# A change to a kernel

A Trainium2 kernel in raw Bass. Each change is traced through the code before it is run; then its result is given, and at the end why.

## The inputs

From the reference program:

~~~python
kernel_name = 'mk_adaln_d4_jaxref_r8_15a42c'
~~~

The reference program's inputs, by name, type and shape:

~~~text
L0_attn_x: float32 [16, 256, 256]
L0_attn_log_decay: float32 [16]
L0_attn_Wq: float32 [256, 256]
L0_attn_Wk: float32 [256, 256]
L0_attn_Wv: float32 [256, 256]
L0_attn_Wo: float32 [256, 256]
L0_attn_Wg1: float32 [256, 16]
L0_attn_Wg2: float32 [16, 256]
L0_attn_norm_w: float32 [256]
L0_ffn_lut: float32 [16]
L0_ffn_gate_idx: int32 [688, 256]
L0_ffn_up_idx: int32 [688, 256]
L0_ffn_down_idx: int32 [256, 688]
L0_c: float32 [16, 256]
L0_wmod: float32 [256, 1536]
L1_attn_Wq: float32 [256, 256]
L1_attn_Wk: float32 [256, 256]
L1_attn_Wv: float32 [256, 256]
L1_attn_Wo: float32 [256, 256]
L1_attn_lq1: float32 [8]
L1_attn_lk1: float32 [8]
L1_attn_lq2: float32 [8]
L1_attn_lk2: float32 [8]
L1_ffn_gate_w: float32 [8, 256]
L1_ffn_expert_w: float32 [8, 256, 256]
L1_ffn_expert_b: float32 [8, 256]
L1_c: float32 [16, 256]
L1_wmod: float32 [256, 1536]
L2_attn_B: float32 [128, 256]
L2_attn_C: float32 [256, 128]
L2_attn_D: float32 [256]
L2_ffn_weight: float32 [256, 256]
L2_ffn_lora_A: float32 [8, 16, 256]
L2_ffn_lora_B: float32 [8, 256, 16]
L2_ffn_router_w: float32 [8, 256]
L2_c: float32 [16, 256]
L2_wmod: float32 [256, 1536]
L3_attn_w_qkv: float32 [256, 768]
L3_attn_w_out: float32 [256, 256]
L3_attn_decay_param: float32 [16]
L3_ffn_select_weight: float32 [8, 256, 8]
L3_ffn_select_mean_diff: float32 [8, 256]
L3_ffn_imp_center: float32 [8]
L3_ffn_imp_slope: float32 [8]
L3_ffn_lora_update: float32 [8, 256, 8]
L3_ffn_lora_degen: float32 [8, 256, 8]
L3_ffn_bias_w: float32 [8, 256]
L3_ffn_debias_w: float32 [8, 256]
L3_c: float32 [16, 256]
L3_wmod: float32 [256, 1536]
~~~

## The kernel

This version passes the check below. Parts that the changes do not touch are left out, as marked.

~~~python
import math
from contextlib import ExitStack
import numpy as np
import concourse.bass as bass
from concourse import mybir
F32 = mybir.dt.float32
F32R = mybir.dt.float32r
BF16 = mybir.dt.bfloat16
I32 = mybir.dt.int32
ALU = mybir.AluOpType
ACT = mybir.ActivationFunctionType
AX = mybir.AxisListType
P = 128
B = 16
T = 256
TT = T // P
D = 256
KH = D // P
LAYERS = 4
SECTIONS = 6
LN_EPS = 1e-5
HEADS = 16
HD = D // HEADS
INTER = 688
FT = -(-INTER // P)
LUT = 16
# ... lines 27 to 30 left out
E = 8
NS = 64
LORA_SCALE = 2.0
PHASES = ["L0_attn", "L0_ffn", "L1_attn", "L1_ffn", "L2_attn", "L2_ffn", "L3_attn", "L3_ffn"]
class Idx:
    def __init__(self, reg, off):
        self.reg, self.off = reg, off
    def __add__(self, k):
        return Idx(self.reg, self.off + k)
    def __sub__(self, k):
        return Idx(self.reg, self.off - k)
    @property
    def n(self):
        return self.off if self.reg is None else self.reg + self.off
    @property
    def par(self):
        return self.off % 2
    @property
    def ok(self):
        return self.reg is not None or 0 <= self.off < B
class Sig:
    def __init__(self, sem, base, per):
        self.sem, self.base, self.per = sem, base, per
# ... lines 54 to 68 left out
        self.bias_ps, self.clip, self.den_ps, self.e, self.ed = \
# ... lines 70 to 79 left out
        self.n_ps, self.num, self.o, self.oT, self.og = \
# ... lines 81 to 110 left out
def layout(**inputs):
# ... lines 112 to 118 left out
    ident = np.eye(P, dtype=f)
# ... lines 120 to 157 left out
    rows = lambda w: w.transpose(1, 0, 2).reshape(D, NS)
# ... lines 159 to 171 left out
def build(nc, ins, y_out, first=0, last=8):
    ctx = ExitStack()
    with ctx:
        def sem(name):
            return ctx.enter_context(nc.semaphore(name))
        taken = {}
        def sb(name, shape, dt=F32, stack=ctx):
            taken[stack] = taken.get(stack, 0) + math.prod(shape[1:]) * (2 if dt == BF16 else 4)
            return stack.enter_context(nc.sbuf_tensor(name, shape, dt))
# ... lines 181 to 206 left out
        sigs = []
        for p in range(first, last):
            per = {n: 1 for n in common} | per_phase.get(PHASES[p], {})
            sigs.append(Signals(lambda n: Sig(sems[n], base[n], per.get(n, 0))))
            for n, k in per.items():
                base[n] += B * k
        def ga_loaded(pl, b):
            v = 16 * (B // 2) * pl + 16 * (b.off // 2 + 1)
            return ga_in[b.par], v if b.reg is None else b.reg * 8 + v
# ... lines 216 to 226 stand in the diff
        scT = sb("scT", [P, LAYERS, KH, B])
        modT = sb("modT", [P, 2 * LAYERS, 2, KH, B])
        hT = [sb(f"hT{i}", [P, KH, T]) for i in range(2)]
        xn = [sb(f"xn{i}", [P, TT, D]) for i in range(2)]
# ... lines 231 to 239 left out
        rank = sb("rank", [P, TT, E])
# ... lines 241 to 247 left out
        y_sb = [sb(f"y_sb{i}", [P, TT, D]) for i in range(2)]
        ga_dram = nc.dram_tensor("ga_dram", (2 * LAYERS, B, D), F32, kind="Internal").ap()
        PS = ctx.enter_context(nc.psum_tensor("PS", [P, 8, 512], F32))
        half_set = sem("half_set")
        setup = {n: sem("set_" + n) for n in ("exp", "wo", "decay", "pads", "dexp", "dsum", "ddec",
                                                    "we_hi", "we_lo", "lut_step", "f_ps", "f_step", "f_set", "a_zero", "a_wo", "a_dot", "a_exp", "a_lam",
                                                    "a_pad", "a_one")}
        wbuf = lambda n, shape, k=2, dt=F32: [sb(f"{n}{i}", shape, dt, work) for i in range(k)]
        work = ExitStack()
        we_lo = sb("we_lo", [P, KH, E, D], F32, work)
        work.close()
        work = ExitStack()
# ... lines 260 to 264 left out
        work = ExitStack()
# ... lines 266 to 271 left out
        work = ExitStack()
# ... lines 273 to 283 left out
        l3_mx, l3_ht, l3_oms = wbuf("l3_mx", [NS + E, T]), wbuf("l3_ht", [P, TT, D]), wbuf("l3_oms", [P, TT])
        l3_n, l3_z, l3_zz = sb("l3_n", [E, T], F32, work), sb("l3_z", [E, T], F32, work), sb("l3_zz", [NS + E, T], F32, work)
        l3_ez, l3_ee, l3_y1 = sb("l3_ez", [P, TT, E], F32, work), sb("l3_ee", [P, TT, E], F32, work), sb("l3_y1", [P, TT, D], F32, work)
        work.close()
        lut_lo = sb("lut_lo", [P, 2 * KH * INTER + FT * D])
        l2_dd_set = sem("l2_dd_set")
# ... lines 290 to 298 stand in the diff
        l2_b = sb("l2_b", [P, KH, P], F32, work)
        l2_c = sb("l2_c", [P, D], F32, work)
        l2_d = sb("l2_d", [P, KH], F32, work)
        l2_dd = sb("l2_dd", [P, KH, P], F32, work)
        l2_st = [sb(f"l2_st{i}", [P, T], F32, work) for i in range(2)]
        work.close()
        work = ExitStack()
        SLICE = (2 * KH * INTER + FT * D) // B
        l0_idx = sb("l0_idx", [P, B, SLICE], I32, work)
# ... lines 308 to 313 stand in the diff
        l0_wg2 = sb("l0_wg2", [HD, D], F32, work)
        l0_ld = sb("l0_ld", [P, HEADS], F32, work)
        l0_nw = sb("l0_nw", [P, KH], F32, work)
        l0_age = sb("l0_age", [P, T], F32, work)
        causal = sb("causal", [P, T], F32, work)
        l0_side = sb("l0_side", [P, 2], F32, work)
        l0_decay = sb("l0_decay", [P, HEADS, T], F32, work)
        l0_lut = sb("l0_lut", [P, LUT], F32, work)
        l0_step = sb("l0_step", [P, LUT // 2], F32, work)
        qT, kT = wbuf("l0_qT", [P, KH, 2, T]), wbuf("l0_kT", [P, KH, T])
# ... lines 324 to 332 stand in the diff
        l1_w = {n: sb("l1_w" + n, [P, KH, D], F32, work) for n in "qkvo"}
        lam_v, lam_p, lam = sb("lam_v", [P, 2, 2, 8], F32, work), sb("lam_p", [P, 2, 8], F32, work), sb("lam", [P, 3], F32, work)
        ident_b = sb("ident_b", [P, P], BF16, work)
        later4 = sb("later4", [P, 4, P], BF16, work)
        earlier4 = sb("earlier4", [P, 4, P], BF16, work)
        QS, KS = wbuf("QS", [P, 16, 2, T], 2, BF16), wbuf("KS", [P, 16, T], 2, BF16)
        l1_vpad, mparts = wbuf("l1_vpad", [P, TT, HEADS, 32]), wbuf("mparts", [P, TT, P], 2, BF16)
        qk32, qk_rest = sb("qk32", [P, 2, KH * T], F32, work), sb("qk_rest", [P, 2, KH * T], F32, work)
        qk_parts = wbuf("qk_parts", [P, 3, 2, KH * T], 2, BF16)
        negmax = wbuf("negmax", [P, TT, 32])
        m_rest = sb("m_rest", [P, TT, 16], F32, work)
        maxT = wbuf("maxT", [48, T], 2, BF16)
        pw = [wbuf(f"pw{i}_", [P, 2, T]) for i in range(2)]
        pz = wbuf("pz", [P, 4, P])
# ... lines 347 to 354 left out
        before = taken[work] + 9 * 1024 - here
        work = ExitStack()
        sb("before", [P, before // 4], F32, work)
# ... lines 358 to 362 left out
        work = ExitStack()
# ... lines 364 to 367 left out
        work = ExitStack()
# ... lines 369 to 381 left out
        qk_dram = nc.dram_tensor("qk_dram", (2, 3, 2, KH, P, T), BF16, kind="Internal").ap()
# ... lines 383 to 389 left out
        def ln_stats(dve, pl, s, b):
            if pl == 0:
                if b.reg is None and b.off < 4:
                    dve.wait_ge(x_in[0], 16)
                else:
                    dve.wait_ge(x_in[1], 16)
            else:
                dve.wait_ge(*sigs[pl - 1].x(b))
# ... lines 398 to 405 left out
        def ln_rstd(pool, pl, s, b):
# ... lines 407 to 409 left out
            pool.tensor_tensor(rs[b.par][:, :], mv[b.par][:, :, 1], eps[:, 0:TT], ALU.add).then_inc(s.rstd_raw.sem, 1)
            pool.wait_ge(*s.rstd_raw(b))
            pool.tensor_tensor(rs[b.par][:, :], rs[b.par][:, :], half[:, 0:TT], ALU.pow).then_inc(s.rstd.sem, 1)
        def ln_apply(dve, pl, s, b):
# ... lines 414 to 420 left out
        def ln_transpose(pe, pl, s, b):
# ... lines 422 to 429 left out
        def modulate(act, pl, s, b):
            sub = first + pl
# ... lines 432 to 450 left out
        def add_to_x(pool, pl, s, b):
            pool.wait_ge(*s.y(b))
            pool.tensor_tensor(xb(b), xb(b), y_sb[b.par][:, :, :], ALU.add).then_inc(s.x.sem, 1)
        def psum_free(pe, pl):
            if pl > 0:
                pe.wait_ge(*sigs[pl - 1].y(Idx(None, B - 1)))
            elif first > 0:
                mod_done(pe)
        def memory_free(eng, pl):
            if pl > 0:
                if first + pl == 1:
                    eng.wait_ge(*sigs[pl - 1].x(Idx(None, B - 1)))
            elif first > 0:
                mod_done(eng)
        def mod_done(eng):
            eng.wait_ge(ga_scr, 16 * LAYERS)
            eng.wait_ge(mod_sems["col"], LAYERS)
        begun = {}
        depth = lambda step, pl: (2 if step in (ln_stats, ln_rstd) else 1) + (1 if first + pl == 2 else 0)
        def ahead(step, eng, pl, i, k):
            b = i + k
            if b.reg is not None or b.off < B:
                if b.ok and (b.reg is not None or b.off >= begun.get((step, pl), 0)):
                    step(eng, pl, sigs[pl], b)
            elif i.off < B and pl + 1 < len(sigs) and b.off - B < depth(step, pl + 1):
# ... lines 476 to 542 stand in the diff
            return PS[0:rows, i, :]
# ... lines 544 to 553 stand in the diff
                        last_ = pe.matmul(bank(bk)[:, m * T:(m + 1) * T], l0_w[n][:, kh, m * P:(m + 1) * P],
                                          hT[b.par][:, kh, :], start=kh == 0, stop=kh == 1)
                last_.then_inc(done.sem, 1)
            def project_q(b):
                pe.wait_ge(*s.h(b))
# ... lines 559 to 564 stand in the diff
                elif (b - 1).ok:
                    pe.wait_ge(*s.kg(b - 1))
                project_T(b, "k", 2, s.k_ps)
            def project_v(b):
# ... lines 569 to 574 left out
            def project_g1(b):
                pe.wait_ge(*s.k(b))
                for kh in range(KH):
                    last_ = pe.matmul(PS[0:HD, 2, 0:T], l0_wg1[:, kh, :], hT[b.par][:, kh, :], start=kh == 0, stop=kh == 1)
# ... lines 579 to 604 left out
            def values(b, m):
                pe.wait_ge(*s.prob(b, 8 * m + 8))
                if m == 0:
                    pe.wait_ge(*s.v(b))
                    if (b - 1).ok:
                        pe.wait_ge(*s.oT(b - 1))
# ... lines 611 to 618 left out
            def by_token(b, i):
                pe.wait_ge(*s.oT(b))
# ... lines 621 to 644 left out
            def slot(i):
# ... lines 646 to 665 left out
                ahead(ln_transpose, pe, pl, i, 1)
# ... lines 667 to 669 left out
                    values(c, 1)
                if i.ok:
                    project_gate(i)
                if d.ok:
# ... lines 674 to 686 stand in the diff
                    act.wait_ge(*s.picked(b - 1))
                for j in range(LUT // 2):
                    last_ = act.activation(l0_tree[:, j, :], l0_bits[:, 0, :], ACT.Identity, bias=l0_lut[:, 2 * j:2 * j + 1],
                                           scale=l0_step[:, j:j + 1])
                last_.then_inc(s.leaf.sem, 1)
            def slot(i):
                c, d = i - 1, i - 2
                if i.ok:
# ... lines 695 to 697 left out
                    for side in range(2):
                        last_ = act.activation(qT[i.par][:, :, side, :], bank(1).rearrange("p (m t) -> p m t", m=KH), ACT.Silu,
                                               scale=l0_side[:, side:side + 1])
# ... lines 701 to 703 left out
                if i.ok:
# ... lines 705 to 714 left out
                    act.activation(g1T[i.par][:, :], PS[0:HD, 2, 0:T], ACT.Copy).then_inc(s.kg.sem, 1)
                ahead(modulate, act, pl, i, 1)
                if d.ok:
# ... lines 718 to 720 left out
                    act.activation(ogT_sb[:, :, :].rearrange("p k t -> p (k t)"), bank(2), ACT.Copy).then_inc(s.ogT.sem, 1)
                if c.ok:
# ... lines 723 to 725 left out
                    act.activation(oT[:, :, :].rearrange("p m t -> p (m t)"), bank(7), ACT.Copy).then_inc(s.oT.sem, 1)
# ... lines 727 to 737 left out
        def l0a_vector(dve, pl, s):
            memory_free(dve, pl)
            dve.wait_ge(w_in[0], 16 * len(weights[0]))
            for m in range(KH):
                last_ = dve.tensor_scalar(l0_wo_n[:, m, :], l0_w["o"][:, m, :], l0_nw[:, m:m + 1], HD ** 0.5, ALU.mult, ALU.mult)
            last_.then_inc(setup["wo"], 1)
# ... lines 744 to 752 left out
            def choose(b, level):
# ... lines 754 to 759 left out
                both = l0_tree[:, :, :].rearrange("p (j a k) n -> p j a k n", a=2, k=1 << level - 1)
                dve.copy_predicated(both[:, :, 0, 0, :], l0_bits[:, level, :].unsqueeze(1).broadcast_to([P, n, SLICE]),
                                    both[:, :, 1, 0, :]).then_inc(s.tree.sem, 1)
            def chosen_hi(b):
                dve.wait_ge(*s.tree(b, 3))
                if not (b - 1).ok:
                    dve.wait_ge(M["ga"], LAYERS)
                split_hi(dve, lut_slice(lut_hi, b), l0_tree[:, 0, :]).then_inc(s.pick.sem, 1)
            def decayed(b, jobs):
                for j in jobs:
# ... lines 770 to 774 left out
                    if first_:
                        dve.tensor_tensor(prob_a[m][:, r, :, :], bank(3 + j % 4).rearrange("p (a t) -> p a t", a=2),
                                          l0_decay[:, h:h + 2, :], ALU.mult).then_inc(s.prob.sem, 1)
                    else:
                        dve.tensor_tensor(prob_b[m][:, r, :, :], bank(3 + j % 4)[:, 0:2 * P].rearrange("p (a t) -> p a t", a=2),
                                          l0_decay[:, h:h + 2, 0:P], ALU.mult).then_inc(s.prob.sem, 1)
            def slot(i):
                c, d = i - 1, i - 2
                if d.ok:
# ... lines 784 to 788 left out
                    dve.scalar_tensor_tensor(u_sb[:, :, :].rearrange("p t d -> p (t d)"),
                                             gate[d.par][:, :, :].rearrange("p t d -> p (t d)"), 1.0, bank(2),
                                             ALU.add, ALU.mult).then_inc(s.u.sem, 1)
# ... lines 792 to 797 left out
                ahead(ln_apply, dve, pl, i, 1)
                if c.ok:
                    choose(c, 1)
                    decayed(c, range(8, 12))
                    choose(c, 2)
# ... lines 803 to 812 stand in the diff
                if i.ok:
                    bits(i)
                if d.ok:
                    dve.wait_ge(*s.y_ps(d))
                    gated(dve, pl, s, d, bank(2).rearrange("p (t d) -> p t d", t=TT))
            def mean_square(b):
# ... lines 819 to 821 left out
                dve.tensor_reduce(ms_sb[:, :], sq_sb[:, :, :].rearrange("p t (h e) -> p (t h) e", e=HD), AX.X, ALU.add)\
                   .then_inc(s.ms.sem, 1)
            slots(dve, slot, -2, LOOP0, B + 1)
        def lut_slice(to, b):
            return to[:, :].rearrange("p (b n) -> p b n", b=B)[:, bass.ds(b.n, 1), :].rearrange("p a n -> p (a n)")
        def l0a_pool(pool, pl, s):
# ... lines 828 to 832 left out
            def group_norm(b):
                pool.wait_ge(*s.ms(b))
                pool.tensor_tensor(ms_sb[:, :], ms_sb[:, :], eps_sum[:, 0:TT * HEADS], ALU.add).then_inc(s.rn_raw.sem, 1)
                pool.wait_ge(*s.rn_raw(b))
                pool.tensor_tensor(ms_sb[:, :], ms_sb[:, :], half[:, 0:TT * HEADS], ALU.pow).then_inc(s.rn.sem, 1)
# ... lines 838 to 840 left out
                pool.tensor_tensor(og_sb[:, :, :].rearrange("p t (h e) -> p (t h) e", e=HD),
                                   u_sb[:, :, :].rearrange("p t (h e) -> p (t h) e", e=HD),
                                   ms_sb[:, :].unsqueeze(2).broadcast_to([P, TT * HEADS, HD]), ALU.mult).then_inc(s.og.sem, 1)
# ... lines 844 to 866 left out
        def l0f_tensor(pe, pl, s):
            psum_free(pe, pl)
            pe.wait_ge(*sigs[pl - 1].picked(Idx(None, B - 1)))
# ... lines 870 to 903 left out
        def l0f_wait_gu(eng, s, b, m):
            if m == FT - 1:
                eng.wait_ge(*s.hfree(b))
            else:
                eng.wait_ge(*s.gate_ps(b, m + 1))
        def l0f_scalar(act, pl, s):
            memory_free(act, pl)
            def slot(i):
                if i.ok:
                    for m in range(FT):
# ... lines 914 to 919 left out
                        act.activation(act_sb[m % 3][0:r, :], PS[0:r, 1 + m % 3, 0:T], ACT.Silu).then_inc(s.gate.sem, 1)
# ... lines 921 to 982 left out
        def l3a_tensor(pe, pl, s):
            psum_free(pe, pl)
            pe.wait_ge(w_in[6], 16 * len(weights[6]))
# ... lines 986 to 994 left out
            def denominators(b):
                pe.wait_ge(*s.qs(b))
                if (b - 1).ok:
                    pe.wait_ge(*s.clip(b - 1))
                for t in range(TT):
                    for m in range(KH):
                        at = t * HEADS + m * (P // HD)
# ... lines 1002 to 1037 left out
        def l3a_scalar(act, pl, s):
            memory_free(act, pl)
            act.wait_ge(w_in[6], 16 * len(weights[6]))
# ... lines 1041 to 1047 left out
            def widen(b):
# ... lines 1049 to 1051 left out
                act.activation(l3_wide[:, :, :].rearrange("p t (h e) -> p (t h) e", e=HD),
                               l3_den[:, :, :].rearrange("p t h -> p (t h)").unsqueeze(2).broadcast_to([P, TT * HEADS, HD]),
                               ACT.Copy).then_inc(s.wide.sem, 1)
            def slot(i):
                if i.ok:
# ... lines 1057 to 1061 left out
                    act.activation(l3_v[:, :], bank(3), ACT.Copy).then_inc(s.v.sem, 1)
# ... lines 1063 to 1066 left out
        def l3a_vector(dve, pl, s):
            memory_free(dve, pl)
            def features(i, n, done, ready):
# ... lines 1070 to 1073 left out
                dve.scalar_tensor_tensor(l3_qk[n][:, :, :].rearrange("p k t -> p (k t)"), l3_e[n][:, :], 1.0, l3_r[n][:, :],
                                         ALU.min, ALU.add).then_inc(done.sem, 1)
            def over_den(b):
# ... lines 1077 to 1080 left out
                dve.tensor_scalar(den, bank(6)[:, 0:TT * HEADS], EPS_DEN, None, ALU.max).then_inc(s.clip.sem, 1)
                dve.wait_ge(*s.clip(b))
# ... lines 1083 to 1111 left out
            dve.wait_ge(w_in[6], 16 * len(weights[6]))
            dve.wait_ge(setup["dexp"], 1)
            dve.tensor_scalar(l3_dec[:, :], l3_dec[:, :], 1.0, None, ALU.add).then_inc(setup["dsum"], 1)
# ... lines 1115 to 1159 left out
        def route(dve, pl, s, b):
            n = [0]
            def link(ins):
                n[0] += 1
                ins.then_inc(s.rt.sem, 1)
# ... lines 1165 to 1180 left out
            dve.tensor_tensor(rt_g[b.par][:, :, :], rt_o[:, 0], rt_o[:, 1], ALU.add).then_inc(s.g.sem, 1)
# ... lines 1182 to 1194 left out
        def gates_T_copy(act, pl, s, b, bk):
            act.wait_ge(*s.gT_ps(b))
            act.activation(rt_gT[:, :], PS[0:E, bk, 0:T], ACT.Copy).then_inc(s.gT.sem, 1)
        def l1f_tensor(pe, pl, s):
            psum_free(pe, pl)
            pe.wait_ge(w_in[3], 16 * len(weights[3]))
# ... lines 1201 to 1235 left out
        def l1f_scalar(act, pl, s):
            memory_free(act, pl)
            def slot(i):
                b = i
                if b.ok:
# ... lines 1241 to 1244 left out
                    act.activation(l1_acc[b.par][:, :, :].rearrange("p t d -> p (t d)"), bank(7), ACT.Copy).then_inc(s.acc0.sem, 1)
# ... lines 1246 to 1249 left out
        def l1f_vector(dve, pl, s):
            memory_free(dve, pl)
            dve.wait_ge(w_in[3], 16 * len(weights[3]))
            if pl:
                dve.wait_ge(*sigs[pl - 1].x(Idx(None, B - 1)))
# ... lines 1255 to 1262 left out
            def slot(i):
# ... lines 1264 to 1266 left out
                if b.ok:
                    n = 0
                    for q in range(4):
                        for e in range(2):
                            for t in range(TT):
# ... lines 1272 to 1282 left out
                                dve.scalar_tensor_tensor(l1_acc[b.par][:, t, :], bank(1 + (2 * q + t) % 4)[:, e * D:(e + 1) * D],
                                                         rt_g[b.par][:, t, x_:x_ + 1], l1_acc[b.par][:, t, :],
                                                         ALU.mult, ALU.add).then_inc(s.acc.sem, 1)
# ... lines 1286 to 1313 left out
        def l2f_tensor(pe, pl, s):
            psum_free(pe, pl)
            pe.wait_ge(w_in[5], 16 * len(weights[5]))
# ... lines 1317 to 1472 left out
        def l3f_vector(dve, pl, s):
# ... lines 1474 to 1489 left out
            def slot(i):
                ahead(ln_apply, dve, pl, i, 1)
                if (i - 1).ok:
# ... lines 1493 to 1498 left out
                    dve.tensor_tensor(l3_n[:, :], l3_n[:, :], PS[0:E, 3, 0:T], ALU.mult).then_inc(s.zr.sem, 1)
# ... lines 1500 to 1510 left out
                if (i - 2).ok:
# ... lines 1512 to 1515 left out
                    dve.tensor_tensor(l3_zz[:, :], PS[0:NS + E, 7, 0:T], l3_mx[b.par][:, :], ALU.mult).then_inc(s.zz.sem, 1)
                if (i - 1).ok:
                    b = i - 1
                    n = [0]
                    def link(ins):
                        n[0] += 1
                        ins.then_inc(s.tk.sem, 1)
# ... lines 1523 to 1527 left out
                    dve.tensor_scalar(l3_oms[b.par][:, :], rt_m[:, 0, :], -1.0, 1.0, ALU.mult, ALU.add).then_inc(s.oms.sem, 1)
                    dve.tensor_tensor(rt_g[b.par][:, :, :], rt_o[:, 0], rt_m[:, 0, :].unsqueeze(2).broadcast_to([P, TT, E]),
                                      ALU.mult).then_inc(s.g.sem, 1)
                if (i - 2).ok:
# ... lines 1532 to 1535 left out
                    for t in range(TT):
                        dve.scalar_tensor_tensor(l3_y1[:, t, :], l3_ht[b.par][:, t, :], l3_oms[b.par][:, t:t + 1],
                                                 bank(4)[:, t * D:(t + 1) * D], ALU.mult, ALU.add).then_inc(s.y1.sem, 1)
# ... lines 1539 to 1557 left out
        def l1a_tensor(pe, pl, s):
            psum_free(pe, pl)
            pe.wait_ge(w_in[2], 16 * len(weights[2]))
# ... lines 1561 to 1614 left out
            def max_T(b, half_):
                pe.wait_ge(*s.mparts(b, half_ + 1))
                pe.wait_ge(*s.max(b, 12 * half_ + 10))
                to = PS[:, 1, :].bitcast(BF16)
# ... lines 1619 to 1648 left out
            def values(b, gg):
                pe.wait_ge(*s.prob(b, 3 * gg + 3))
                if gg:
                    pe.wait_ge(*s.oT(b, gg))
                elif (b - 1).ok:
                    pe.wait_ge(*s.oT(b - 1))
                at = gg % 2 * T
# ... lines 1656 to 1664 left out
            def by_token(b):
                pe.wait_ge(*s.oT(b))
# ... lines 1667 to 1728 left out
        def l1a_scalar(act, pl, s):
# ... lines 1730 to 1732 left out
            def copy_maxT(b, half_):
# ... lines 1734 to 1736 left out
                act.activation(maxT[half_][:, :], PS[0:48, 1, :].bitcast(BF16)[:, 0:T], ACT.Copy).then_inc(s.mT.sem, 1)
            def exps(b, gg):
                for n in range(3):
# ... lines 1740 to 1745 left out
                    to = pw[gg % 2][n][:, :, :] if n < 2 else pz[gg % 2][:, :, :]
                    act.activation(to.rearrange("p a n -> p (a n)"), bank(4 + n), ACT.Exp).then_inc(s.prob.sem, 1)
            def copy_oT(b, gg):
# ... lines 1749 to 1751 left out
                act.activation(l1_oT[:, gg, :], bank(7)[:, gg % 2 * T:(gg % 2 + 1) * T], ACT.Copy).then_inc(s.oT.sem, 1)
            def slot(i):
                if (i + 1).ok:
                    for n, ps, done, scale in ((1, s.k_ps, s.k, 1.0), (0, s.q_ps, s.q, QK_SCALE)):
# ... lines 1756 to 1761 left out
                        act.activation(qk_parts[(i + 1).par][:, 0, n, :], bank(3 - n), ACT.Copy, scale=scale).then_inc(done.sem, 1)
# ... lines 1763 to 1771 left out
                if (i + 1).ok:
                    act.wait_ge(*s.hfree(i + 1))
                    act.activation(l1_vpad[(i + 1).par][:, :, :, 0:HD].rearrange("p t h e -> p (t h) e"),
                                   bank(2).rearrange("p (t e) -> p t e", e=HD), ACT.Copy).then_inc(s.v.sem, 1)
# ... lines 1776 to 1781 left out
                if (i - 1).ok:
                    act.wait_ge(*s.ogT_ps(i - 1))
                    act.activation(l1_ogT[:, :, :].rearrange("p k t -> p (k t)"), bank(4), ACT.Copy).then_inc(s.ogT.sem, 1)
# ... lines 1785 to 1788 left out
        def l1a_vector(dve, pl, s):
            memory_free(dve, pl)
            dve.wait_ge(w_in[2], 16 * len(weights[2]))
# ... lines 1792 to 1795 left out
            dve.tensor_reduce(lam[:, 0:2], lam_p[:, :, :], AX.X, ALU.add).then_inc(setup["a_dot"], 1)
# ... lines 1797 to 1800 left out
            def maxima(b, gg):
                for n in range(3):
                    dve.wait_ge(*s.max_ps(b, 3 * gg + n + 1))
                    if n == 0:
                        to, src = negmax[b.par][:, 0, 4 * gg:4 * gg + 4], bank(1).rearrange("p (j k) -> p j k", j=4)
                    else:
                        h = 4 * gg + 2 * (n - 1)
                        to, src = negmax[b.par][:, 1, h:h + 2], bank(1 + n).rearrange("p (j k) -> p j k", j=2)
                    dve.tensor_reduce(to, src, AX.X, ALU.max, negate=True).then_inc(s.max.sem, 1)
            def by_token(b):
                for n in range(4):
# ... lines 1812 to 1817 left out
                    dve.tensor_tensor(l1_t[:, qt, 16 * gh:16 * gh + 16, :], o[:, :, 0:HD],
                                      rl_.unsqueeze(2).broadcast_to([P, 16, HD]), ALU.mult).then_inc(s.u.sem, 1)
# ... lines 1820 to 1824 left out
            def slot(i):
                ahead(ln_stats, dve, pl, i, 3)
                for k in range(8):
# ... lines 1828 to 1833 left out
                    if (i - 1).ok:
# ... lines 1835 to 1837 left out
                        if k == 5:
                            dve.wait_ge(*s.sq(b))
                            dve.tensor_reduce(l1_ms[:, :], l1_sq[:, :, :], AX.X, ALU.add).then_inc(s.ms.sem, 1)
# ... lines 1841 to 1865 left out
        def l1a_pool(pool, pl, s):
# ... lines 1867 to 1870 left out
            def split_qk(b):
# ... lines 1872 to 1875 left out
                pool.tensor_tensor(qk_parts[b.par][:, 1, :, :], qk_rest[:, :, :], zero[:, :].unsqueeze(1).broadcast_to([P, 2, KH * T]), ALU.add).then_inc(s.split.sem, 1)
# ... lines 1877 to 1879 left out
            def split_max(b, half_):
# ... lines 1881 to 1889 left out
                pool.tensor_tensor(part(0), m, nil, ALU.add).then_inc(s.msplit.sem, 1)
# ... lines 1891 to 1893 left out
                pool.tensor_tensor(part(1), rest, nil, ALU.add).then_inc(s.msplit.sem, 1)
                pool.wait_ge(*s.msplit(b, 3 * half_ + 3))
                pool.tensor_tensor(part(2), rest, part(1), ALU.subtract).then_inc(s.mparts.sem, 1)
            def slot(i):
# ... lines 1898 to 1902 left out
                if (i - 1).ok:
# ... lines 1904 to 1907 left out
                    pool.tensor_tensor(l1_ms[:, :], l1_ms[:, :], eps_sum1[:, 0:TT * HEADS], ALU.add).then_inc(s.rn_raw.sem, 1)
                    pool.wait_ge(*s.rn_raw(b))
                    pool.tensor_tensor(l1_ms[:, :], l1_ms[:, :], half[:, 0:TT * HEADS], ALU.pow).then_inc(s.rn.sem, 1)
# ... lines 1911 to 1922 left out
        def l1a_stack_sync(sp, pl, s, i):
# ... lines 1924 to 1929 left out
            for pr in range(2):
                for c, terms in ((0, Q_TERMS), (1, K_TERMS)):
                    for n, part in enumerate(terms):
                        src = qk_dram[i.par, part, c].rearrange("m (g r d) t -> r d (m g) t", g=8, r=2)[pr]
                        r0 = 64 * pr + 8 * n
                        to = QS[i.par][r0:r0 + 8, :, pr, :] if c == 0 else KS[i.par][r0:r0 + 8, :, :]
                        sp.dma_start(to, src).then_inc(stack_in[i.par], 16)
                r0 = 64 * pr + M_ROW
                sp.dma_start(QS[i.par][r0:r0 + 3, :, pr, :], ins["no_max"]).then_inc(stack_in[i.par], 16)
# ... lines 1939 to 1949 left out
        def l2a_tensor(pe, pl, s):
            psum_free(pe, pl)
            pe.wait_ge(w_in[4], 48)
# ... lines 1953 to 1975 left out
        def l2a_scalar(act, pl, s):
            memory_free(act, pl)
            def slot(i):
                if i.ok:
# ... lines 1980 to 1982 left out
                    act.activation(l2_st[i.par][:, :], PS[:, 1, 0:T], ACT.Tanh).then_inc(s.state.sem, 1)
                ahead(modulate, act, pl, i, 1)
            slots(act, slot, -1, (2, 14), B - 1)
        def l2a_vector(dve, pl, s):
            memory_free(dve, pl)
            dve.wait_ge(w_in[4], 48)
# ... lines 1989 to 1991 left out
            def slot(i):
                ahead(ln_stats, dve, pl, i, 2)
                ahead(ln_apply, dve, pl, i, 1)
                if i.ok:
                    dve.wait_ge(*s.hfree(i))
                    gated(dve, pl, s, i, PS[:, 2 + i.par, :].rearrange("p (t d) -> p t d", t=TT))
            slots(dve, slot, -2, (2, 14), B - 1)
        def plain_pool(pool, pl, s):
            memory_free(pool, pl)
            def slot(i):
                ahead(ln_rstd, pool, pl, i, 2)
                if (i - 1).ok:
                    add_to_x(pool, pl, s, i - 1)
            slots(pool, slot, -2, (4, 14), B)
        tensor_of = {0: l0a_tensor, 1: l0f_tensor, 2: l1a_tensor, 3: l1f_tensor, 5: l2f_tensor, 7: l3f_tensor, 6: l3a_tensor, 4: l2a_tensor}
# ... lines 2007 to 2020 stand in the diff
                (earlier4[:, :, :], ins["earlier4"])],
            3: [(l1_we[:, :, :, :], ins["l1_we"]), (l1_gw[:, :, :], ins["l1_gw"]), (l1_eb[:, :], ins["l1_eb"])],
            5: [(l2_la[:, :, :], ins["l2_la"]), (l2_w[:, :, :], ins["l2_w"]), (l2_rw[:, :, :], ins["l2_rw"]),
                (l2_lb[:, :], ins["l2_lb"]), (l2_sel[:, :], ins["l2_sel"])],
            7: [(l3_sw[:, :, :], ins["l3_sw"]), (l3_up[:, :, :], ins["l3_up"]), (l3_md[:, :, :], ins["l3_md"]),
                (l3_db[:, :, :], ins["l3_db"]), (l3_mdr[:, :], ins["l3_mdr"]), (l3_cs[:, :], ins["l3_cs"]), (l3_dg[:, :], ins["l3_dg"]),
                (l3_blk[:, :], ins["l3_blk"]), (l3_own[:, :], ins["l3_own"]), (l3_e72[:, :], ins["l3_e72"]),
                (l3_tail[:, :], ins["l3_tail"]), (l3_one[:, :], ins["l3_one"])],
            6: [(l3_wqkv[:, :, :], ins["l3_wqkv"]), (l3_wo[:, :, :], ins["l3_wo"]), (l3_head[:, :], ins["l3_head"]),
                (l3_dec[:, :], ins["l3_dec"])],
            4: [(l2_b[:, :, :], ins["l2_b"]), (l2_c[:, :], ins["l2_c"]), (l2_d[:, :], ins["l2_d"])]}
        @block.sync
# ... lines 2033 to 2041 stand in the diff
            mod_sync(sp)
            if first:
# ... lines 2044 to 2049 stand in the diff
                pl = p - first
                def slot(i):
                    if i.ok:
                        gate_load(sp, pl, sigs[pl], i)
                    if i.reg is None and i.off == 1 and pl + 1 < len(sigs):
                        if pl:
                            sp.wait_ge(*sigs[pl - 1].x(Idx(None, B - 1)))
                        for to, src in weights[p + 1]:
                            sp.dma_start(to, src).then_inc(w_in[p + 1], 16)
                    if p == 2:
                        if (i + 1).ok:
                            l1a_sync(sp, pl, sigs[pl], i + 1)
                        l1a_max_sync(sp, pl, sigs[pl], i, 0)
# ... lines 2063 to 2065 left out
                    if p == last - 1 and (i - 2).ok:
                        o = i - 2
                        sp.wait_ge(*sigs[pl].x(o))
                        sp.dma_start(y_out[bass.ds(o.n, 1)].rearrange("a (t p) d -> p (a t) d", p=P), xb(o)).then_inc(out_done, 16)
                slots(sp, slot, -1 if p == 2 else 0, (4, 14), B - 1)
            for o in (Idx(None, B - 2), Idx(None, B - 1)):
                sp.wait_ge(*sigs[-1].x(o))
# ... lines 2073 to 2075 left out
        def _(pool):
            pool.memset(eps[:, :], LN_EPS)
            pool.memset(zero[:, :], 0.0)
            pool.memset(eps_sum[:, :], 4 * HD * LN_EPS)
            pool.memset(eps_sum1[:, :], HD * LN_EPS)
            pool.memset(half[:, :], -0.5).then_inc(half_set, 1)
# ... lines 2082 to 2093 stand in the diff
        def _(dve):
            mod_vector(dve)
            for p in range(first, last):
                vector_of[p](dve, p - first, sigs[p - first])
        @block.tensor
        def _(pe):
            mod_tensor(pe)
            for p in range(first, last):
                tensor_of[p](pe, p - first, sigs[p - first])
def declare_and_build(nc, arrays, first=0, last=8):
    ins = {k[3:]: nc.dram_tensor(k, v.shape, mybir.dt.from_np(v.dtype), kind="ExternalInput").ap() for k, v in arrays.items()}
    out = nc.dram_tensor("y_out", (B, T, D), F32, kind="ExternalOutput").ap()
    build(nc, ins, out, first, last)
# ... lines 2107 to 2114 left out
~~~

## The check

Each version is built for the chip and then run in the instruction-level simulator with its race detector on. The run must end, and the outputs must be finite and agree with the reference within bounds. A version can fail by a data race, a semaphore race, a deadlock, NaN or inf, wrong values, a read of memory that it has not written, or a refusal by the build. The simulator fills memory that was never written with NaN and refuses most reads of bytes that still belong to an earlier tile.

## Change 1, to the kernel above

~~~diff
--- before.py
+++ after.py
@@ -216,11 +216,12 @@
         x_in = [sem("x_in_first"), sem("x_in_rest")]
         const_in = sem("const_in")
         idx_in = sem("idx_in")
-        wmod_in = [sem("wmod_in0"), sem("wmod_in1")]
+        wmod_in = [sem(f"wmod_in{i}") for i in range(LAYERS)]
+        table_in = sem("table_in")
         ga_scr = sem("ga_scratch")
         w_in = [sem(f"w_in_{p}") for p in range(8)]
         out_done = sem("out_done")
-        mod_sems = {n: sem("mod_" + n) for n in ("silu", "rows_ps", "rows", "col_ps", "col", "sign", "clip", "both", "ga")}
+        mod_sems = {n: sem("mod_" + n) for n in ("silu", "rows_ps", "col_ps", "col", "sign", "clip", "both", "ga")}
         X = sb("X", [P, B, TT, D])
         ident = sb("ident", [P, P])
         cT = sb("cT", [P, LAYERS, KH, B])
@@ -290,9 +291,8 @@
         ffn_size = max(taken[w] for w in taken if w is not ctx)
         beyond = ffn_size - 4 * (2 * KH * INTER + FT * D)
         work = ExitStack()
-        wmod = [sb(f"wmod{i}", [P, KH, SECTIONS * D], F32, work) for i in range(2)]
-        mrow = sb("mrow", [B, SECTIONS, D], F32, work)
-        g_out = sb("g_out", [B, 2, D], F32, work)
+        wmod = [sb(f"wmod{i}", [P, KH, SECTIONS * D], F32, work) for i in range(LAYERS)]
+        g_out = [sb(f"g_out{i}", [B, 2, D], F32, work) for i in range(LAYERS)]
         work.close()
         work = ExitStack()
         sb(f"beyond{len(taken)}", [P, beyond // 4], F32, work)
@@ -308,6 +308,9 @@
         l0_bits = sb("l0_bits", [P, 4, SLICE], I32, work)
         l0_tree = sb("l0_tree", [P, LUT // 2, SLICE], F32, work)
         u_sb, sq_sb, og_sb, ogT_sb = (sb("l0_" + n, [P, TT, D], F32, work) for n in ("u", "sq", "og", "ogT"))
+        oT = sb("l0_oT", [P, KH, T], F32, work)
+        ms_sb = sb("l0_ms", [P, TT * HEADS], F32, work)
+        prob_a, prob_b = wbuf("l0_prob_a", [P, 4, 2, T]), wbuf("l0_prob_b", [P, 4, 2, P])
         l0_w = {n: sb("l0_w" + n, [P, KH, D], F32, work) for n in "qkvo"}
         l0_wo_n = l0_w["o"]
         l0_wg1 = sb("l0_wg1", [P, KH, HD], F32, work)
@@ -324,9 +327,6 @@
         vpad = wbuf("l0_vpad", [P, TT, HEADS // 2, 4, HD])
         g1T = wbuf("l0_g1T", [HD, T])
         gate = wbuf("l0_gate", [P, TT, D])
-        prob_a, prob_b = wbuf("l0_prob_a", [P, 4, 2, T]), wbuf("l0_prob_b", [P, 4, 2, P])
-        oT = sb("l0_oT", [P, KH, T], F32, work)
-        ms_sb = sb("l0_ms", [P, TT * HEADS], F32, work)
         work.close()
         work = ExitStack()
         sb(f"beyond{len(taken)}", [P, beyond // 4], F32, work)
@@ -476,67 +476,69 @@
                 step(eng, pl + 1, sigs[pl + 1], Idx(None, b.off - B))
                 begun[step, pl + 1] = b.off - B + 1
         M = mod_sems
+        def early(step, eng):
+            if first == 0:
+                step(eng, 0, sigs[0], Idx(None, 0))
+                begun[step, 0] = 1
         def mod_tensor(pe):
             pe.wait_ge(const_in, 16 * n_const)
             pe.wait_ge(M["silu"], 1)
             for i in range(LAYERS):
-                pe.wait_ge(wmod_in[i % 2], 16 * (i // 2 + 1))
-                if i:
-                    pe.wait_ge(M["rows"], i)
-                for n in range(3):
-                    for kh in range(KH):
-                        last_ = pe.matmul(PS[0:B, 1 + n, :], scT[:, i, kh, :], wmod[i % 2][:, kh, n * 512:(n + 1) * 512],
-                                          start=kh == 0, stop=kh == KH - 1)
+                w = wmod[i][:, :, :].rearrange("p k (s d) -> p k s d", s=SECTIONS)
+                pe.wait_ge(wmod_in[i], 16)
+                for kh in range(KH):
+                    last_ = pe.matmul(PS[0:B, 1 + i, :], scT[:, i, kh, :], w[:, kh, 2:SECTIONS:3, :],
+                                      start=kh == 0, stop=kh == KH - 1)
                 last_.then_inc(M["rows_ps"], 1)
-                pe.wait_ge(M["rows"], i + 1)
-                if i:
-                    pe.wait_ge(M["col"], i)
                 for sub in range(2):
                     for c in range(2):
-                        for kh in range(KH):
-                            at = ((sub * 2 + c) * KH + kh) * B
-                            last_ = pe.transpose(PS[:, 4, at:at + B],
-                                                 mrow[:, 3 * sub + c, kh * P:(kh + 1) * P], ident[0:B, 0:B])
+                        for m in range(KH):
+                            at = i * 8 * B + ((sub * 2 + c) * KH + m) * B
+                            for kh in range(KH):
+                                last_ = pe.matmul(PS[:, 7, at:at + B], w[:, kh, 3 * sub + c, m * P:(m + 1) * P], scT[:, i, kh, :],
+                                                  start=kh == 0, stop=kh == KH - 1)
                 last_.then_inc(M["col_ps"], 1)
+                if i == 1:
+                    early(ln_transpose, pe)
         def mod_scalar(act):
             act.wait_ge(const_in, 16 * n_const)
             act.activation(scT[:, :, :, :], cT[:, :, :, :], ACT.Silu).then_inc(M["silu"], 1)
-            for i in range(LAYERS):
-                act.wait_ge(M["rows_ps"], i + 1)
-                if i:
-                    act.wait_ge(M["col_ps"], i)
-                    act.wait_ge(M["both"], i)
-                act.activation(mrow[:, :, :].rearrange("p s d -> p (s d)"), PS[0:B, 1:4, :].rearrange("p a n -> p (a n)"),
-                               ACT.Copy).then_inc(M["rows"], 1)
-                if i == 2 and first == 0:
-                    l0a_tables(act)
+            if first == 0:
+                l0a_tables(act)
+                act.wait_ge(M["col"], 1)
+            early(modulate, act)
         def mod_vector(dve):
             for i in range(LAYERS):
+                dve.wait_ge(M["rows_ps"], i + 1)
+                g = PS[0:B, 1 + i, :].rearrange("p (s d) -> p s d", s=2)
+                size, twice = y_sb[0][0:B], y_sb[1][0:B]
+                if i:
+                    dve.wait_ge(M["ga"], i)
+                dve.tensor_scalar(twice, g, 0.0, 2.0, ALU.is_ge, ALU.mult).then_inc(M["both"], 1)
+                dve.tensor_scalar(size, g, -1.0, None, ALU.mult).then_inc(M["sign"], 1)
+                dve.wait_ge(M["sign"], i + 1)
+                dve.tensor_tensor(size, size, g, ALU.max).then_inc(M["clip"], 1)
+                dve.wait_ge(M["clip"], 2 * i + 1)
+                dve.tensor_scalar(size, size, 0.25, None, ALU.max).then_inc(M["clip"], 1)
+                dve.wait_ge(M["clip"], 2 * i + 2)
+                dve.wait_ge(M["both"], i + 1)
+                dve.scalar_tensor_tensor(g_out[i][:, :, :], twice, -1.0, size, ALU.add, ALU.mult).then_inc(M["ga"], 1)
                 dve.wait_ge(M["col_ps"], i + 1)
-                cols = PS[:, 4, 0:8 * B].rearrange("p (s c k) -> p s c k", s=2, c=2)
+                cols = PS[:, 7, i * 8 * B:(i + 1) * 8 * B].rearrange("p (s c k) -> p s c k", s=2, c=2)
                 to = modT[:, 2 * i:2 * i + 2, :, :, :].rearrange("p s c k b -> p s c (k b)")
                 dve.tensor_copy(to[:, :, 0, :], cols[:, :, 0, :])
                 dve.tensor_scalar(to[:, :, 1, :], cols[:, :, 1, :], 1.0, None, ALU.add).then_inc(M["col"], 1)
-                g = mrow[:, 2:SECTIONS:3, :]
-                size, twice = y_sb[0][0:B], y_sb[1][0:B]
-                if i:
-                    dve.wait_ge(M["ga"], i)
-                dve.scalar_tensor_tensor(size, g, -1.0, g, ALU.mult, ALU.max).then_inc(M["sign"], 1)
-                dve.tensor_scalar(twice, g, 0.0, 2.0, ALU.is_ge, ALU.mult).then_inc(M["both"], 1)
-                dve.wait_ge(M["sign"], i + 1)
-                dve.tensor_scalar(size, size, 0.25, None, ALU.max).then_inc(M["clip"], 1)
-                dve.wait_ge(M["clip"], i + 1)
-                dve.wait_ge(M["both"], i + 1)
-                if i:
-                    dve.wait_ge(ga_scr, 16 * i)
-                dve.scalar_tensor_tensor(g_out[:, :, :], twice, -1.0, size, ALU.add, ALU.mult).then_inc(M["ga"], 1)
+                if i == 0:
+                    early(ln_stats, dve)
+                    early(ln_apply, dve)
+                    if first == 0:
+                        dve.wait_ge(setup["exp"], 1)
+                        dve.tensor_tensor(l0_decay[:, :, :], l0_decay[:, :, :],
+                                          causal[:, :].unsqueeze(1).broadcast_to([P, HEADS, T]), ALU.mult).then_inc(setup["decay"], 1)
         def mod_sync(sp):
             for i in range(LAYERS):
-                if i + 2 < LAYERS:
-                    sp.wait_ge(M["rows_ps"], i + 1)
-                    sp.dma_start(wmod[i % 2][:, :, :], ins["wmod"][i + 2].rearrange("(k p) n -> p k n", p=P)).then_inc(wmod_in[i % 2], 16)
                 sp.wait_ge(M["ga"], i + 1)
-                sp.dma_start(ga_dram[2 * i:2 * i + 2].rearrange("s b d -> b s d"), g_out[:, :, :]).then_inc(ga_scr, 16)
+                sp.dma_start(ga_dram[2 * i:2 * i + 2].rearrange("s b d -> b s d"), g_out[i][:, :, :]).then_inc(ga_scr, 16)
             sp.wait_ge(ga_scr, 16 * LAYERS)
         LOOP0 = (4, 14)
         def bank(i, rows=P):
@@ -544,10 +546,9 @@
         JOBS = [(m, r, first_) for m in range(KH) for first_ in (True, False) for r in range(4)]
         N_JOBS = len(JOBS)
         def l0a_tensor(pe, pl, s):
-            psum_free(pe, pl)
             pe.wait_ge(w_in[0], 16 * len(weights[0]))
-            pe.wait_ge(setup["wo"], 1)
             pe.wait_ge(setup["pads"], 1)
+            pe.wait_ge(M["ga"], LAYERS)
             def project_T(b, n, bk, done):
                 for m in range(KH):
                     for kh in range(KH):
@@ -559,6 +560,9 @@
                 if (b - 1).ok:
                     pe.wait_ge(*s.gate(b - 1))
                 project_T(b, "q", 1, s.q_ps)
+                if not (b - 1).ok:
+                    pe.wait_ge(M["col"], LAYERS)
+                    pe.wait_ge(setup["wo"], 1)
             def project_k(b):
                 if (b - 2).ok:
                     pe.wait_ge(*s.u(b - 2))
@@ -674,13 +678,14 @@
                     out(d)
             slots(pe, slot, -1, LOOP0, B + 1)
         def l0a_tables(act):
-            act.wait_ge(w_in[0], 16 * len(weights[0]))
+            act.wait_ge(table_in, 16 * len(tables))
             for h in range(HEADS):
                 last_ = act.activation(l0_decay[:, h, :], l0_age[:, :], ACT.Exp, scale=l0_ld[:, h:h + 1])
             last_.then_inc(setup["exp"], 1)
         def l0a_scalar(act, pl, s):
             memory_free(act, pl)
             act.wait_ge(setup["lut_step"], 1)
+            act.wait_ge(M["col"], LAYERS)
             def leaves(b):
                 act.wait_ge(*s.bits(b))
                 if (b - 1).ok:
@@ -803,10 +808,8 @@
                     decayed(c, range(12, 16))
                     choose(c, 3)
                 if i.reg is None and i.off == 0:
-                    dve.wait_ge(setup["exp"], 1)
-                    dve.tensor_tensor(l0_decay[:, :, :], l0_decay[:, :, :], causal[:, :].unsqueeze(1).broadcast_to([P, HEADS, T]),
-                                      ALU.mult).then_inc(setup["decay"], 1)
                     dve.wait_ge(setup["decay"], 1)
+                    dve.wait_ge(ga_scr, 16 * LAYERS)
                 ahead(ln_stats, dve, pl, i, 2)
                 if c.ok:
                     chosen_hi(c)
@@ -2007,14 +2010,13 @@
         scalar_of = {0: l0a_scalar, 1: l0f_scalar, 2: l1a_scalar, 3: l1f_scalar, 5: l2f_scalar, 7: l3f_scalar, 6: l3a_scalar, 4: l2a_scalar}
         vector_of = {0: l0a_vector, 1: l0f_vector, 2: l1a_vector, 3: l1f_vector, 5: l2f_vector, 7: l3f_vector, 6: l3a_vector, 4: l2a_vector}
         pool_of = {0: l0a_pool, 1: l0f_pool, 2: l1a_pool, 3: l1f_pool, 7: l3f_pool, 6: l3a_pool}
-        consts = [(ident[:, :], ins["ident"]), (rank[:, :, :], ins["rank"]), (cT[:, :, :, :], ins["c"])]
+        consts = [(cT[:, :, :, :], ins["c"]), (ident[:, :], ins["ident"])]
         n_const = len(consts)
         rows = lambda x: x.partition_broadcast(P)
+        tables = [(l0_ld[:, :], rows(ins["l0_ld"])), (l0_age[:, :], ins["l0_age"]), (causal[:, :], ins["causal"])]
         weights = {0: [(l0_w[n][:, :, :], ins["l0_w" + n]) for n in "qkvo"] + [
-            (l0_wg1[:, :, :], ins["l0_wg1"]), (l0_wg2[:, :], ins["l0_wg2"]), (l0_ld[:, :], rows(ins["l0_ld"])),
-            (l0_nw[:, :], ins["l0_nw"]),
-            (l0_age[:, :], ins["l0_age"]), (causal[:, :], ins["causal"]), (l0_side[:, :], ins["l0_side"]),
-            (l0_lut[:, :], rows(ins["l0_lut"]))],
+            (l0_wg1[:, :, :], ins["l0_wg1"]), (l0_wg2[:, :], ins["l0_wg2"]), (rank[:, :, :], ins["rank"]),
+            (l0_nw[:, :], ins["l0_nw"]), (l0_side[:, :], ins["l0_side"]), (l0_lut[:, :], rows(ins["l0_lut"]))],
             1: [],
             2: [(l1_w[n][:, :, :], ins["l1_w" + n]) for n in "qkvo"] + [
                 (lam_v[:, :, :, :], rows(ins["lam_v"])), (ident_b[:, :], ins["ident_b"]), (later4[:, :, :], ins["later4"]),
@@ -2033,9 +2035,13 @@
         def _(sp):
             for to, src in consts:
                 sp.dma_start(to, src).then_inc(const_in, 16)
-            for i in range(2):
+            for i in range(LAYERS):
                 sp.dma_start(wmod[i][:, :, :], ins["wmod"][i].rearrange("(k p) n -> p k n", p=P)).then_inc(wmod_in[i], 16)
-            sp.dma_start(X[:, 0:4], ins["x"][0:4].rearrange("b t p d -> p b t d")).then_inc(x_in[0], 16)
+                if i == 0 and first == 0:
+                    for to, src in tables:
+                        sp.dma_start(to, src).then_inc(table_in, 16)
+                if i == 1:
+                    sp.dma_start(X[:, 0:4], ins["x"][0:4].rearrange("b t p d -> p b t d")).then_inc(x_in[0], 16)
             if first == 0:
                 for to, src in weights[first]:
                     sp.dma_start(to, src).then_inc(w_in[first], 16)
@@ -2044,6 +2050,7 @@
                 for to, src in weights[first]:
                     sp.dma_start(to, src).then_inc(w_in[first], 16)
             if first == 0:
+                sp.wait_ge(M["col_ps"], LAYERS)
                 sp.dma_start(l0_idx[:, :, :], ins["l0_idx"].rearrange("p (b n) -> p b n", b=B)).then_inc(idx_in, 16)
             sp.dma_start(X[:, 4:B], ins["x"][4:B].rearrange("b t p d -> p b t d")).then_inc(x_in[1], 16)
             for p in range(first, last):
@@ -2082,12 +2089,12 @@
             if first == 0:
                 l0a_pads(pool)
             pool.wait_ge(half_set, 1)
+            early(ln_rstd, pool)
             for p in range(first, last):
                 pool_of.get(p, plain_pool)(pool, p - first, sigs[p - first])
         @block.scalar
         def _(act):
             mod_scalar(act)
-            act.wait_ge(M["col"], LAYERS)
             for p in range(first, last):
                 scalar_of[p](act, p - first, sigs[p - first])
         @block.vector
~~~

### Trace

**Step 1. The diff, hunk by hunk.**
- Semaphores: `wmod_in` becomes one per layer, `table_in` is new, `mod_rows` goes.
- `wmod` has four buffers instead of two, `g_out` four, and `mrow` goes.
- Layer 0 stack: `oT`, `ms_sb`, `prob_a` and `prob_b` move ahead of `l0_w`.
- `early` is new. `mod_tensor` writes gate rows to banks 1 to 4 and columns to bank 7. `mod_scalar`, `mod_vector` and `mod_sync` are rewritten.
- `l0a_tensor`: `psum_free` and the first `wo` wait go. `ga` is awaited first, `col` and `wo` after the first `project_q`.
- `l0a_tables` waits on `table_in`. `l0a_scalar` waits for `col` 4.
- `l0a_vector`: the decay multiply moves to `mod_vector`, and a `ga_scr` 64 wait is added.
- `consts`, `tables` and `weights[0]` are regrouped. The SP load order changes, and `idx_in`'s DMA waits for `col_ps` 4.
- Pool gets `early(ln_rstd, pool)`. The scalar block loses its `col` wait.

**Step 2. SBUF overlay.** Do weight loads land on `wmod`? One `wmod` is 2·1536·4 = 12288 B, so four take 49152. Four `g_out` of 2048 bring the end to 57344. The layer 0 stack starts at the same base:
- `l0_idx` 0–17152, `l0_bits` to 21440, `l0_tree` to 30016
- the four of `u`, `sq`, `og`, `ogT` to 38208, `oT` to 40256, `ms_sb` to 40384
- `prob_a` to 56768, `prob_b` to 64960

`l0_w` starts at 64960, above 57344, so the early weight and table DMAs miss `wmod`. The stack's total is unchanged, and `ffn_size` is taken before `wmod`.

**Step 3. Buffers below 57344.** `l0_idx` overlaps `wmod[0]` and `wmod[1]`. Its DMA follows `sp.wait_ge(M["col_ps"], LAYERS)`, and matmuls complete in order, so every read of `wmod` is over. `l0_bits`, `l0_tree` and `u_sb` come after DVE has itself waited for `col_ps` 4. `g_out` (49152–57344) lies under `prob_a` and `prob_b0`. The printed `decayed` calls take `c`, hence slot 1 or later, and DVE passes `ga_scr` 64 in slot 0. The DMA reads are finished by then.

**Step 4. New loads.** `wmod_in[i]` reaches 16 once and has one DMA each. `table_in` reaches 48 for three tables, and `l0a_tables` waits for all of them. `causal` is covered for DVE through `setup["exp"]`. `rank` is now in `weights[0]`; its use is in left-out lines. `cT` and `ident` stay under `const_in` 32.

**Step 5. DVE arithmetic.** `twice` is 2·(g≥0), `size` is −g, then max(−g, g), then at least 0.25, and the product is (twice−1)·size. That is the old value. `clip` grows by 2 per layer: waits of 1 and 2 at i=0, 7 and 8 at i=3. `tensor_tensor(size, size, g, ...)` has one PSUM operand and one SBUF operand. The `ga` i wait orders reuse of `twice` and `size`. Each layer has its own `g_out`, so dropping the `ga_scr` wait is harmless there.

**Step 6. Column matmuls.** `lhsT` is [128,128] of section 3·sub+c, `rhs` is [128,16], and the output is [128,16], which gives the transposed rows directly. The offset order s, c, m matches the view `p s c k`. Each pair starts with kh=0 and ends with kh=1 before the next start, so clearing the bank's written bits harms no open sum. The gate slice `2:SECTIONS:3` takes sections 2 and 5, 512 values, one bank.

**Step 7. Deadlock?** DVE at i=0 needs x_in[0], Pool's rstd, and `exp` from ACT, which needs only const and table loads. SP issues these without a wait. PE's `early` transpose needs DVE's i=0 `ln_apply`; ACT's `early(modulate)` needs that transpose and `col` 1. No printed edge turns back. `ln_transpose`'s bank and Pool's pad waits are left out.

**Step 8. Rows in PSUM.** Banks 2 to 4 are fresh for i=1 to 3, so rows of layer i+1 do not touch the bank DVE reads for layer i. `l0a_tensor` reuses banks 1 to 4 only after `M["ga"]` 4, which follows DVE's last reads of g.

**Step 9. Columns in PSUM: can PE write bank 7 while DVE reads it?** The removed lines held `if i: pe.wait_ge(M["col"], i)` before the column writes. In the new loop PE's only per-layer wait is `pe.wait_ge(wmod_in[i], 16)`.

At i=0 PE writes columns 0–127 of bank 7 and raises `col_ps` to 1. DVE passes `col_ps` ≥ 1 and runs `tensor_copy` and `tensor_scalar` on `PS[:, 7, 0:128]`. PE, once `wmod_in[1]` is 16, writes 128–255 of the same bank, on all four quadrants. The bytes are disjoint, the bank is not.

Does anything else order them? PE's `early(ln_transpose)` at the end of i=1 waits for DVE's `ln_apply`, which follows the i=0 reads, so layers 2 and 3 come after those. Layer 1's writes against the layer 0 reads have no edge.

Layer 2: PE writes 256–383 and layer 3 384–511, waiting only for DMA. After the i=0 `ln_apply` DVE still has the decay multiply of 16·256 = 4096 elements per partition, then the layer 1 gate chain, and only then reads 128–255. PE's layer 2 or 3 writes can fall in that time. PE has no wait on `col` until after `project_q(0)`.

**Step 10. Does disjointness within a bank excuse it?** The Trainium skill's PSUM page says that TensorE writes and VectorE reads in one bank and quadrant collide even at disjoint columns, raising an error and giving wrong reads, and that guarding must be by bank. The kernel elsewhere follows this: phase 2's `values` alternates halves of bank 7 (`at = gg % 2 * T`), yet waits `s.oT(b, gg)`, the copy of the other half, which byte overlap alone would not need.

**Step 11. Remaining places.** Bank 7's use by layer 0 comes after `M["col"]` 4. `modT` for layer 0 is covered for `modulate` by `act.wait_ge(M["col"], 1)`. The decay product is ordered by `setup["decay"]`.

**Step 12. Weighing.** Overlay, counts and values close. The unclosed place is bank 7: layer i+1 column matmuls against DVE's layer i copies, with the `M["col"]` wait removed. The forecast is a PSUM bank conflict; the remaining doubt is whether the detector judges by bank or by bytes.

Verdict before the run: it fails with a data race (chance of passing: 38 in 100).

### Result

The version failed with a data race.

~~~text
PsumBankConflict: PSUM bank conflict (core 0): DVE READ(PS) and the earlier PE WRITE(PS) both use PSUM bank 7, partitions 0-31, and nothing orders them: the earlier instruction is PE instruction #28 and engine DVE is only synchronized with PE instructions through #18.
Prior Instruction I-10277 :  PE Matmult out=[dt.float32@PS_set+3760:[[4096, 128], [1, 16]]] in=[dt.float32@scT_set+48:[[128, 128], [1, 16]], dt.float32@wmod1_set+1920:[[3072, 128], [1, 128]]] start_tensor_calc=False stop_tensor_calc=True tile_size=(128, 128) tile_position=(0, 0) 
Current Instruction I-5224 : DVE TensorCopy wait:S[mod_col_ps]>=1 out=[dt.float32@modT_set:[[512, 128], [64, 2], [1, 32]]] in=[dt.float32@PS_set+3584:[[4096, 128], [64, 2], [1, 32]]] 
~~~

## Trying a fix

Step 9 found this fault. PE #28 writes column 3760 = 7·512 + 128 + 48, layer 1's s=0, c=1, m=1, kh=1; DVE's TensorCopy reads layer 0 from 3584 after `mod_col_ps` ≥ 1. The dropped `M["col"]` wait must return before each later layer's column matmuls.

~~~diff
--- before.py
+++ after.py
@@ -491,4 +491,6 @@
                                       start=kh == 0, stop=kh == KH - 1)
                 last_.then_inc(M["rows_ps"], 1)
+                if i:
+                    pe.wait_ge(M["col"], i)
                 for sub in range(2):
                     for c in range(2):
~~~

`col` reaches i only after DVE has read layer i-1's columns, so all three later writes of bank 7 are ordered. PE raises `rows_ps` before waiting, and DVE's layer 0 block waits for neither PE's layer 1 columns nor its early transpose, so no cycle shows. Gate rows keep separate banks. The remaining risk is a hidden fault in the left-out bank of `ln_transpose` or the left-out pad waits. Chance of passing: 85 in 100.

The patched version passed the check.

The run confirms that the restored `col` wait closes the conflict and that no hidden fault shows in the simulator; the patched version was not run on a chip. It cures the fault for all three later layers. It gives up some overlap: PE's layer 2 columns, and all PE work behind them, wait for `col` 2, hence for DVE's decay multiply. Waiting ahead of the gate rows would also order bank 7, but hold back more.

## Why change 1 failed

The deciding rule is in the Trainium skill's PSUM page: guard by bank and quadrant, not by address. Before the change, all layers shared one column bank too, bank 4, and `pe.wait_ge(M["col"], i)` kept PE off it until DVE had copied the previous layer.

A chip is exposed too: when the accesses overlap, that page reports a collision error and wrong reads even at disjoint columns. Not run on a chip.

The trace in hindsight. The forecast of failure was right, and step 9 decided it by naming the kind of pair that was reported. The result settles the doubt left in step 12: for two different engines in PSUM the detector judges by bank and quadrant, not by bytes. Step 9's second case, layer 2 or 3 writes against layer 1's reads, was not reported; the patched version orders it as well, through `col` 2 before layer 2's columns and `col` 3 before layer 3's. The early transpose edge in steps 7 and 9 rested on left-out lines.

To carry over. When a change packs several rounds of results into one PSUM bank at separate columns and drops the wait for the reader, check every pair of accesses by two different engines, reads and writes alike, by bank and quadrant, not by bytes.
